# Adjacency build: wide one-hots at fixed PSUM columns for the first two steps of each superstep, and the scratch layout for their tables

A Trainium2 kernel in raw Bass, reviewed for correctness before it was run.

## The reference

~~~python
import numpy as np
import jax
import jax.numpy as jnp
def _softmax(x, axis=-1):
    return jax.nn.softmax(x, axis=axis)
def _gelu(x):
    return jax.nn.gelu(x, approximate=True)
def _silu(x):
    return jax.nn.silu(x)
def _sigmoid(x):
    return jax.nn.sigmoid(x)
def _layernorm(x, axis=-1, eps=1e-05):
    m = jnp.mean(x, axis=axis, keepdims=True)
    v = jnp.var(x, axis=axis, keepdims=True)
    return (x - m) / jnp.sqrt(v + eps)
def _scatter_add(tgt, idx, src, axis=0):
    return tgt.at[idx].add(src)
def _segment_sum(src, seg, n):
    return jax.ops.segment_sum(src, seg, n)
kernel_name = 'mk_gnn_resnorm_d2_gnn_r32_cf1a9b'
def setup_inputs(seed: int=0):
    np.random.seed(seed)
    _w = jnp.asarray
    def _rec_inputs():
        import jax
        import jax.numpy as jnp
        _gk = jax.random.key(seed)
        x = -0.0003713 + 1 * jax.random.normal(jax.random.fold_in(_gk, 1), (3125, 128), jnp.float32)
        src = jax.random.randint(jax.random.fold_in(_gk, 2), (100000,), 0, 3125, jnp.int32)
        dst = jnp.minimum((3125 * jax.random.uniform(jax.random.fold_in(_gk, 3), (100000,)) ** 2.0).astype(jnp.int32), 99999)
        _o = jnp.argsort(dst, stable=True)
        src = src[_o]
        dst = dst[_o]
        return (x, src, dst)
    x, src, dst = _rec_inputs()
    def _L0_gnn_setup():
        import jax, jax.numpy as jnp
        import numpy as np
        N_NODES = 3125
        N_EDGES = 50000
        D_IN = 128
        D_HID = 128
        D_OUT = 128
        def _sage_conv(x, src, dst, W_l, b_l, W_r):
            msg = x[src]
            summed = jax.ops.segment_sum(msg, dst, num_segments=N_NODES)
            cnt = jax.ops.segment_sum(jnp.ones((src.shape[0],), x.dtype), dst, num_segments=N_NODES)
            aggr = summed / jnp.maximum(cnt, 1.0)[:, None]
            return aggr @ W_l + b_l + x @ W_r
        key = jax.random.key(seed)
        ks = jax.random.split(key, 8)
        x = jax.random.normal(ks[0], (N_NODES, D_IN), dtype=jnp.float32)
        edge_index = jax.random.randint(ks[1], (2, N_EDGES), 0, N_NODES, dtype=jnp.int32)
        s = 1.0 / np.sqrt(D_IN)
        W_l0 = jax.random.uniform(ks[2], (D_IN, D_HID), jnp.float32, -s, s)
        b_l0 = jnp.zeros((D_HID,), jnp.float32)
        W_r0 = jax.random.uniform(ks[3], (D_IN, D_HID), jnp.float32, -s, s)
        W_l1 = jax.random.uniform(ks[4], (D_HID, D_OUT), jnp.float32, -s, s)
        b_l1 = jnp.zeros((D_OUT,), jnp.float32)
        W_r1 = jax.random.uniform(ks[5], (D_HID, D_OUT), jnp.float32, -s, s)
        return {'x': x, 'edge_index': edge_index, 'W_l0': W_l0, 'b_l0': b_l0, 'W_r0': W_r0, 'W_l1': W_l1, 'b_l1': b_l1, 'W_r1': W_r1}
    _L0_gnn_all = _L0_gnn_setup()
    _L0_gnn_in = {k: v for k, v in _L0_gnn_all.items() if k in ('W_l0', 'b_l0', 'W_r0', 'W_l1', 'b_l1', 'W_r1')}
    del _L0_gnn_all
    def _L1_gnn_setup():
        import jax, jax.numpy as jnp
        import numpy as np
        TOPK = 2
        key = jax.random.key(seed)
        ks = jax.random.split(key, 18)
        N, E = (625, 10000)
        IN, H, OUT, L = (128, 256, 128, 3)
        NW, NS = (4, 4)
        NE = NW + NS
        def w(k, shape, fan):
            return jax.random.normal(k, shape, dtype=jnp.float32) / np.float32(np.sqrt(fan))
        inp = {'x': jax.random.normal(ks[0], (N, IN), dtype=jnp.float32), 'edge_index': jax.random.randint(ks[1], (2, E), 0, N, dtype=jnp.int64), 'W_in': w(ks[2], (IN, H), IN), 'b_in': jnp.zeros((H,), jnp.float32), 'router_W': w(ks[3], (L, 2 * H, NE), 2 * H), 'router_b': jnp.zeros((L, NE), jnp.float32), 'weak_W': w(ks[4], (L, NW, H, H), H), 'weak_b': jnp.zeros((L, NW, H), jnp.float32), 'strong_W1': w(ks[5], (L, NS, H, 2 * H), H), 'strong_b1': jnp.zeros((L, NS, 2 * H), jnp.float32), 'strong_W2': w(ks[6], (L, NS, 2 * H, H), 2 * H), 'strong_b2': jnp.zeros((L, NS, H), jnp.float32), 'conf_W': w(ks[7], (L, H, 1), H), 'conf_b': jnp.zeros((L, 1), jnp.float32), 'W_out': w(ks[8], (H, OUT), H), 'b_out': jnp.zeros((OUT,), jnp.float32)}
        return inp
    _L1_gnn_all = _L1_gnn_setup()
    _L1_gnn_in = {k: v for k, v in _L1_gnn_all.items() if k in ('W_in', 'b_in', 'router_W', 'router_b', 'weak_W', 'weak_b', 'strong_W1', 'strong_b1', 'strong_W2', 'strong_b2', 'conf_W', 'conf_b', 'W_out', 'b_out')}
    del _L1_gnn_all
    return {'x': x, 'src': src, 'dst': dst, 'L0_gnn_W_l0': _L0_gnn_in['W_l0'], 'L0_gnn_b_l0': _L0_gnn_in['b_l0'], 'L0_gnn_W_r0': _L0_gnn_in['W_r0'], 'L0_gnn_W_l1': _L0_gnn_in['W_l1'], 'L0_gnn_b_l1': _L0_gnn_in['b_l1'], 'L0_gnn_W_r1': _L0_gnn_in['W_r1'], 'L1_gnn_W_in': _L1_gnn_in['W_in'], 'L1_gnn_b_in': _L1_gnn_in['b_in'], 'L1_gnn_router_W': _L1_gnn_in['router_W'], 'L1_gnn_router_b': _L1_gnn_in['router_b'], 'L1_gnn_weak_W': _L1_gnn_in['weak_W'], 'L1_gnn_weak_b': _L1_gnn_in['weak_b'], 'L1_gnn_strong_W1': _L1_gnn_in['strong_W1'], 'L1_gnn_strong_b1': _L1_gnn_in['strong_b1'], 'L1_gnn_strong_W2': _L1_gnn_in['strong_W2'], 'L1_gnn_strong_b2': _L1_gnn_in['strong_b2'], 'L1_gnn_conf_W': _L1_gnn_in['conf_W'], 'L1_gnn_conf_b': _L1_gnn_in['conf_b'], 'L1_gnn_W_out': _L1_gnn_in['W_out'], 'L1_gnn_b_out': _L1_gnn_in['b_out']}
def reference(x, src, dst, L0_gnn_W_l0, L0_gnn_b_l0, L0_gnn_W_r0, L0_gnn_W_l1, L0_gnn_b_l1, L0_gnn_W_r1, L1_gnn_W_in, L1_gnn_b_in, L1_gnn_router_W, L1_gnn_router_b, L1_gnn_weak_W, L1_gnn_weak_b, L1_gnn_strong_W1, L1_gnn_strong_b1, L1_gnn_strong_W2, L1_gnn_strong_b2, L1_gnn_conf_W, L1_gnn_conf_b, L1_gnn_W_out, L1_gnn_b_out):
    import jax
    import jax.numpy as jnp
    def _L0_gnn_ref(x, edge_index, W_l0, b_l0, W_r0, W_l1, b_l1, W_r1):
        import jax, jax.numpy as jnp
        import numpy as np
        N_NODES = 3125
        N_EDGES = 50000
        D_IN = 128
        D_HID = 128
        D_OUT = 128
        def _sage_conv(x, src, dst, W_l, b_l, W_r):
            msg = x[src]
            summed = jax.ops.segment_sum(msg, dst, num_segments=N_NODES)
            cnt = jax.ops.segment_sum(jnp.ones((src.shape[0],), x.dtype), dst, num_segments=N_NODES)
            aggr = summed / jnp.maximum(cnt, 1.0)[:, None]
            return aggr @ W_l + b_l + x @ W_r
        src, dst = (edge_index[0], edge_index[1])
        h = jax.nn.relu(_sage_conv(x, src, dst, W_l0, b_l0, W_r0))
        out = _sage_conv(h, src, dst, W_l1, b_l1, W_r1)
        return out
    def _L1_gnn_ref(x, edge_index, W_in, b_in, router_W, router_b, weak_W, weak_b, strong_W1, strong_b1, strong_W2, strong_b2, conf_W, conf_b, W_out, b_out):
        import jax, jax.numpy as jnp
        import numpy as np
        TOPK = 2
        N = x.shape[0]
        L = router_W.shape[0]
        src = edge_index[0]
        dst = edge_index[1]
        deg = jax.ops.segment_sum(jnp.ones(src.shape, x.dtype), dst, num_segments=N)
        deg = jnp.clip(deg, 1.0)[:, None]
        h = x @ W_in + b_in
        rows = jnp.arange(N)[:, None]
        for l in range(L):
            agg = jax.ops.segment_sum(h[src], dst, num_segments=N) / deg
            logits = jnp.concatenate([h, agg], axis=-1) @ router_W[l] + router_b[l]
            vals, idx = jax.lax.top_k(logits, TOPK)
            gates = jax.nn.softmax(vals, axis=-1)
            gate_dense = jnp.zeros_like(logits).at[rows, idx].set(gates)
            weak = jax.nn.relu(jnp.einsum('nh,ehf->nef', agg, weak_W[l]) + weak_b[l])
            sh = jax.nn.relu(jnp.einsum('nh,ehf->nef', agg, strong_W1[l]) + strong_b1[l])
            strong = jnp.einsum('nef,efh->neh', sh, strong_W2[l]) + strong_b2[l]
            experts = jnp.concatenate([weak, strong], axis=1)
            moe = jnp.einsum('ne,neh->nh', gate_dense, experts)
            conf = jax.nn.sigmoid(h @ conf_W[l] + conf_b[l])
            h = h + conf * moe
        return h @ W_out + b_out
    edge_index = jnp.stack([src, dst])
    x = _layernorm(x + _L0_gnn_ref(x, edge_index, L0_gnn_W_l0, L0_gnn_b_l0, L0_gnn_W_r0, L0_gnn_W_l1, L0_gnn_b_l1, L0_gnn_W_r1), axis=-1)
    x = _layernorm(x + _L1_gnn_ref(x, edge_index, L1_gnn_W_in, L1_gnn_b_in, L1_gnn_router_W, L1_gnn_router_b, L1_gnn_weak_W, L1_gnn_weak_b, L1_gnn_strong_W1, L1_gnn_strong_b1, L1_gnn_strong_W2, L1_gnn_strong_b2, L1_gnn_conf_W, L1_gnn_conf_b, L1_gnn_W_out, L1_gnn_b_out), axis=-1)
    return x
_drawn_inputs = setup_inputs
def setup_inputs(seed=0):
    import zlib
    import numpy as np
    out = dict(_drawn_inputs(seed))
    spreads = {'L0_gnn_b_l0': (0.0, 0.1),
     'L0_gnn_b_l1': (0.0, 0.1),
     'L1_gnn_b_in': (0.0, 0.1),
     'L1_gnn_router_b': (0.0, 0.1),
     'L1_gnn_weak_b': (0.0, 0.31),
     'L1_gnn_strong_b1': (0.0, 0.29),
     'L1_gnn_strong_b2': (0.0, 0.1),
     'L1_gnn_conf_b': (0.0, 0.8),
     'L1_gnn_b_out': (0.0, 0.1)}
    factors = {}
    for name, (base, spread) in spreads.items():
        noise = np.random.default_rng([zlib.crc32(name.encode()), seed]).standard_normal(out[name].shape)
        drawn = base * np.exp(spread * noise) if base else spread * noise
        out[name] = jnp.asarray(drawn.astype(out[name].dtype))
    for name, factor in factors.items():
        out[name] = (out[name] * factor).astype(out[name].dtype)
    return out
~~~

## The kernel before

This version passed the check below.

Parts that the change does not touch are left out, as marked.

~~~python
from contextlib import ExitStack
import concourse.bass as bass
from concourse import mybir
from concourse.alu_op_type import AluOpType as ALU
ACT = mybir.ActivationFunctionType
F32 = mybir.dt.float32
F32R = mybir.dt.float32r
BF16 = mybir.dt.bfloat16
I32 = mybir.dt.int32
U32 = mybir.dt.uint32
EPE = mybir.EngineType.PE
EDVE = mybir.EngineType.DVE
EPOOL = mybir.EngineType.Pool
EACT = mybir.EngineType.Activation
P = 128
N = 3125
E = 100000
S = 25
CE = 125
C = E // CE
CP = 100
CJ = C // CP
W = 4
NW = S * P // W
WC = W * S
T = C + NW
G = 8
B16 = 16
RS = 8
GA = 4 * WC
PAD = 512 - GA
NOH = 4
TP = 400
ABSENT_DST = 8000
NB = 5
TB = S // NB
BN = TB * P
HN = BN // 2
NK = 5
SK = S // NK
D = 128
H = 256
NL = 3
NE = 8
NS = 4
FT = 512 // P
GROUPS = ((0, 3), (3, 5))
LN_EPS = 1e-5
ACT_ITEMS = (2, 2)
DVE_ITEMS = (2, 2)
AGG_BANKS = (4, 2)
ACT_STATS = (0, 1)
SUMMED = (4, 2)
DVE_STEPS = (9, 10)
ESP = mybir.EngineType.SP
AX = mybir.AxisListType.X
CAP = 3328
XW = 264
M = 256
SLOTS = 32
LOAD = 4
EARLY = 12
NWD = 4 * NS + 1
PAIRS = ((0, 2), (2, 4), (4, 5))
UNITS = ((0, 1), (1, 2), (2, 3), (3, 5), (5, 10), (10, 15), (15, 20), (20, 25))
def before(counts, p):
    return NB * sum(counts[:p])
def build(nc, x, src, dst, Wl0, bl0, Wr0, Wl1, bl1, Wr1, W_in, b_in, router_W, router_b, weak_W, weak_b,
          strong_W1, strong_b1, strong_W2, strong_b2, conf_W, conf_b, W_out, b_out, out):
    with ExitStack() as ctx:
        def sb(name, shape, dt):
            return ctx.enter_context(nc.sbuf_tensor(name, shape, dt))
        def sem(name):
            return ctx.enter_context(nc.semaphore(name))
        def dram(name, shape, dt):
            return nc.dram_tensor(name, shape, dt, kind="Internal").ap()
        psum = ctx.enter_context(nc.psum_tensor("psum", [P, 8, 512], F32))
# ... lines 78 to 87 left out
        used = [0, P]
        def carve(shape, dt, rows=P):
            n = 1
            for k in shape:
                n *= k
            cols = n * (1 if dt == BF16 else 2)
            a = arena[0:rows, used[0]:used[0] + cols]
            used[0] += cols
            assert used[0] <= 103900, used[0]
            a = a if dt == BF16 else a.bitcast(dt)
            names = "abcd"[:len(shape)]
            if len(shape) > 1:
                a = a.rearrange(f"p ({' '.join(names)}) -> p {' '.join(names)}", **dict(zip(names[1:], shape[1:])))
            return a
        adj = carve([NW * WC], BF16)
        build_from = used[0]
        ones_b = carve([512], BF16)
        zeros_b = carve([P], BF16)
        iota2 = carve([P, 2], BF16)
        lo_of = carve([T], BF16, CE)
        loc_of = carve([T], BF16, CE)
        w_off = carve([T // G], I32, 1)
        w_rel = carve([T], I32, 1)
        oh1 = carve([NOH, B16 // 2, P, 2], BF16, CE)
        wf = oh1[0:1].rearrange("p b n c z -> p (b n c z)")[:, 0:2 * T].bitcast(F32)
        first_w = carve([8, WC], BF16)
        tables_from = used[0]
        step_no = carve([T], F32)
        wdiff = carve([TP], F32, CE)
        iota_f = carve([P], F32)
        used[0] = tables_from
        oh2 = carve([NOH, B16 // 2, WC, 2], BF16, CE)
        first = carve([4, CE], BF16, 1)
        last_w = carve([CJ], I32, CP)
        chunk_no = carve([CJ], I32, CP)
        chunk_end = carve([CJ], F32, CP)
        EK = 2 * CJ * CE * 2
        used[0] = NW * WC - (5 * EK + 2 * CJ * TP)
        tail_from = used[0]
        edge_src = carve([2, CJ, CE], I32, CP)
        edge_dst = carve([2, CJ, CE], I32, CP)
        key_a = carve([2, CJ, CE], I32, CP)
        key_b = carve([2, CJ, CE], I32, CP)
        delta = carve([4, CJ, CE], BF16, CP)
        past = carve([2, CJ, TP], BF16, CP)
        assert used[0] == NW * WC
        used[0] = build_from
        ring = carve([NK, SK, BN], BF16)
        x_all_from = used[0]
        x_all = carve([S, D], F32)
        used[0] = x_all_from
        aggx = carve([BN], F32)
        xT = carve([BN], F32)
        st = carve([TB, 3, H], BF16)
        assert used[0] <= x_all_from + 2 * S * D
        used[0] = 0
        hs = carve([S, 3, H], BF16)
        recip = carve([S * P], F32)
        assert used[0] == S * 2 * H * 2
        halves = nc.alloc_sbuf_tensor_at("halves", [P, S, 2, H], F32R, offset=arena_at)
        weights_from = used[0]
# ... lines 149 to 229 left out
        goal = sb("goal", [P, S], F32)
        rcol = sb("rcol", [P, S], F32)
        zrow = sb("zrow", [P, XW], F32)
        rb0 = sb("rb0", [P, NE + 1], F32)
        bag = sb("bag", [P, NE + 1], F32)
        hin = sb("hin", [P, TB], F32)
        sel = sb("sel", [P, TB + 1, NE], BF16)
        posf = sb("posf", [P, 2, TB], F32)
        pos = sb("pos", [P, 2, TB], U32)
        idf = sb("idf", [P, 2, 2], F32)
        idx = sb("idx", [P, 2, 2], U32)
        binc = sb("binc", [P, 2], F32)
        s_in = sem("edges_in"); s_const = sem("constants"); s_v = sem("vector_steps"); s_past = sem("chunks_past")
        s_gath = sem("keys_gathered"); s_tab = sem("offsets_ready"); s_lo = sem("sources_ready"); s_pad = sem("edges_padded")
        s_gread = sem("keys_read")
        s_oh1 = sem("source_one_hots"); s_oh2 = sem("window_one_hots"); s_step = sem("superstep_summed")
        s_stage = sem("first_window_staged"); s_wide = sem("new_windows_copied"); s_first = sem("first_window_added"); s_zero = sem("adjacency_zeroed")
        s_rel = [sem(f"piece_laid_out_{k}") for k in range(NK)]
        s_dump = [sem(f"piece_stored_{k}") for k in range(NK)]
        s_x = sem("x_in"); s_xpad = sem("x_padded"); s_xst = sem("x_stored"); s_xsp = sem("x_split")
        s_wt = sem("weights_in")
        s_ring = [sem(f"piece_in_{k}") for k in range(NK)]
        s_piece = sem("pieces_used")
        s_hs = [sem(f"splits_in_{b}") for b in range(NB)]
        s_ldh = sem("h_block_in"); s_ldr = sem("residual_block_in")
        s_agg = sem("banks_aggregated"); s_aggf = sem("aggregates_taken")
        s_ta = sem("items_for_scalar"); s_fa = sem("items_taken_by_scalar")
        s_td = sem("items_for_vector"); s_fd = sem("items_taken_by_vector")
        s_ex = sem("statistics_for_scalar"); s_exd = sem("statistics_from_scalar")
        s_res = sem("block_done"); s_split = sem("block_split")
        s_sst = sem("block_stored"); s_hst = sem("splits_stored")
# ... lines 261 to 286 left out
        LJ = (CJ - 1) * CP * CE
# ... lines 288 to 309 left out
        def layout(eng, copy, ks):
            view = adj.rearrange("p (w s d) -> p s w d", s=S, d=W)
            NWB = BN // W
            def block_pieces(b, head=False):
                for k in ks:
                    if not head:
# ... lines 316 to 324 left out
        def _(sp):
            sp.wait_ge(s_pad, 2)
            for a, b in ((edge_src, src), (edge_dst, dst)):
                sp.dma_start(a[:, 0], b.rearrange("(j p e) -> p j e", p=CP, e=CE)).then_inc(s_in, 16)
                sp.dma_start(a[:, 1, 0:CJ - 1], b[CE:CE + LJ].rearrange("(j p e) -> p j e", p=CP, e=CE)).then_inc(s_in, 16)
                sp.dma_start(a[0:CP - 1, 1, CJ - 1], b[CE + LJ:E].rearrange("(p e) -> p e", e=CE)).then_inc(s_in, 16)
            for l in range(NL):
                for kt in range(4):
                    sp.dma_start(rw[:, l, kt, 0:NE], router_W[l, kt * P:(kt + 1) * P]).then_inc(s_wt, 16)
                for kt in range(2):
                    sp.dma_start(rw[:, l, kt, NE:NE + 1], conf_W[l, kt * P:(kt + 1) * P]).then_inc(s_wt, 16)
                sp.dma_start(rbias[:, l, 0:NE], router_b[l:l + 1].broadcast_to((P, NE))).then_inc(s_wt, 16)
                sp.dma_start(rbias[:, l, NE:NE + 1], conf_b[l:l + 1].broadcast_to((P, 1))).then_inc(s_wt, 16)
                for e in range(NS):
                    sp.dma_start(b1v[:, l, NS + e], strong_b1[l, e].rearrange("(f p) -> p f", p=P), allow_slow_non_contiguous=True).then_inc(s_wt, 16)
# ... lines 340 to 342 left out
            for e in range(NE):
                n = CAP // P
                sp.dma_start(xs_d[e * CAP:(e + 1) * CAP].rearrange("(p r) c -> p (r c)", p=P).rearrange("p (n z) -> p n z", n=n),
                              zrow[:, :].unsqueeze(1).broadcast_to((P, n, XW))).then_inc(s_zx, 16)
            sp.dma_start(h_rows[P * S:P * S + SLOTS * M].rearrange("(p r) f -> p r f", p=P),
                         zrow[:, 0:H].unsqueeze(1).broadcast_to((P, SLOTS * M // P, H))).then_inc(s_zx, 16)
            sp.wait_ge(s_xpad, 1)
            sp.dma_start(x_all[:, 0:S - 1], x[0:(S - 1) * P].rearrange("(t p) d -> p t d", p=P)).then_inc(s_x, 16)
            sp.dma_start(x_all[0:N - (S - 1) * P, S - 1], x[(S - 1) * P:N]).then_inc(s_x, 16)
            with sp.Fori(0, NB) as b:
                for k in range(NK):
                    sp.wait_ge(s_rel[k], b + 1)
                    sp.dma_start(adj_d[:, bass.ds(b * NK + k, 1)].rearrange("p o n -> p (o n)"), ring[:, k].rearrange("p s n -> p (s n)")).then_inc(s_dump[k], 16)
            sp.wait_ge(s_x, 32)
            sp.dma_start(x_d, x_all).then_inc(s_xst, 16)
# ... lines 358 to 362 left out
            for o, i in ((bl[0], bl0), (bl[1], bl1), (b_outb, b_out), (b_inb, b_in)):
                sp.dma_start(o, i.unsqueeze(0).broadcast_to((P, i.shape[0]))).then_inc(s_wt, 16)
            def expert_weights(l):
                for e in range(NS):
# ... lines 367 to 369 left out
                    sp.dma_start(w2[:, e], strong_W2[l, e].rearrange("(k p) f -> p k f", p=P)).then_inc(s_wexp, 16)
                sp.dma_start(b2[:, 0:NS], strong_b2[l:l + 1].broadcast_to((P, NS, H))).then_inc(s_wexp, 16)
            def pieces(p, b, head=False):
                for k in range(NK):
                    if not head and k < NK - 1:
                        sp.wait_ge(s_piece, (b + NB * p - 1) * (NK - 1) + k + 1)
                    elif not head:
                        sp.wait_ge(s_agg, at(AGG_BANKS, p, b, 0) - (AGG_BANKS[p] - SUMMED[p]) if not isinstance(b, int) or b
                                   else before(AGG_BANKS, p) - (AGG_BANKS[p - 1] - SUMMED[p - 1]))
                    sp.dma_start(ring[:, k].rearrange("p s n -> p (s n)"), adj_d[:, bass.ds(b * NK + k, 1)].rearrange("p o n -> p (o n)")).then_inc(s_ring[k], 16)
            def states(p, b, head=False):
                if not head:
                    sp.wait_ge(s_sst, (b + NB * p) * 16)
                    sp.wait_ge(s_hst, (b + NB * p) * 16)
                if p == 1:
                    sp.dma_start(hblk[:, :, 0:D], h1_d[:, bass.ds(b * TB, TB)]).then_inc(s_ldh, 16)
                sp.dma_start(rblk, x_d[:, bass.ds(b * TB, TB)]).then_inc(s_ldr, 16)
            def split_in(p):
                for b in range(NB):
# ... lines 389 to 435 left out
            def slots_in(p):
                sp.wait_ge(a_sum, sums_before(blk(p, NB)))
                for j in range(SLOTS):
                    J = slot(p, j)
# ... lines 440 to 447 left out
                    if j > 2:
                        sp.wait_ge(b_yr, 2 * (J - 2))
                    sp.dma_start(xsl[:, J % 3], xs_d[bass.ds(at_row[j % LOAD], M)].rearrange("(h p) c -> p h c", p=P)).then_inc(b_xin[J % 3], 16)
            def new_states_in(p, u):
                t0, t1 = UNITS[u]
# ... lines 453 to 460 left out
            for p in range(2, 5):
# ... lines 462 to 465 left out
                for b in range(NB):
# ... lines 467 to 469 left out
                    elif p > 2:
                        for k in range(NK):
                            if b or k > 2:
                                expert_piece(p, b, k)
                        if b == 1:
# ... lines 475 to 484 left out
            sp.wait_ge(f_st[0], 16 * 3 + 16)
            sp.wait_ge(f_st[1], 16 * 2)
        @block.gpsimd
        def _(pool):
            pool.memset(zrow[:, :], 0.0).then_inc(s_zrow, 1)
            pool.nop().then_inc(s_first, 1)
            pool.memset(edge_src[:, 1], 0).then_inc(s_pad, 1)
            pool.memset(edge_dst[:, 1], ABSENT_DST).then_inc(s_pad, 1)
            pool.iota(chunk_no[:, :], [[CP, CJ]], base=0, channel_multiplier=1).then_inc(s_const, 1)
            pool.iota(step_no[:, :], [[1, T]], base=0, channel_multiplier=0, allow_small_or_imprecise_dtypes=True).then_inc(s_const, 1)
            pool.iota(iota2[:, :, :], [[1, P], [0, 2]], base=0, channel_multiplier=0, allow_small_or_imprecise_dtypes=True).then_inc(s_const, 1)
            pool.iota(iota_f[:, :], [[1, P]], base=0, channel_multiplier=0, allow_small_or_imprecise_dtypes=True).then_inc(s_const, 1)
            pool.memset(ones_b[:, :], 1.0).then_inc(s_const, 1)
            pool.iota(part_no[:, :], [[0, 1]], base=0, channel_multiplier=1, allow_small_or_imprecise_dtypes=True).then_inc(s_const, 1)
            pool.memset(zeros_b[:, :], 0.0).then_inc(s_const, 1)
            pool.memset(adj[:, 0:tail_from].bitcast(I32), 0).then_inc(s_zero, 1)
            pool.wait_ge(s_gath, T // TP)
            pool.memset(adj[:, tail_from:NW * WC].bitcast(I32), 0).then_inc(s_zero, 1)
            pool.wait_ge(s_zero, 2)
            pool.wait_ge(s_tab, 1)
            def adds(i):
                _, off = nc.values_load_multi_w_load_instructions(
                    w_off[0:1, bass.ds(i * RS, RS)], engines=(EPOOL,), min_val=0, max_val=(NW - G - 1) * WC,
                    skip_runtime_bounds_check_because="a window's offset")
                for u in range(RS):
                    pool.wait_ge(s_stage, i * RS + u + 1)
                    pool.wait_ge(s_wide, i * RS + u + 1)
                    pool.wait_ge(s_first, i * RS + u + 1)
                    a = adj[:, bass.ds(off[u], WC)]
                    pool.tensor_tensor(a, first_w[:, u % 8], a, ALU.add).then_inc(s_first, 1)
            with pool.Fori(0, T // G // RS) as i:
                adds(i)
            pool.memset(ones_s[:, :], 1.0).then_inc(s_prep, 1)
            pool.iota(eno[:, :], [[1, NE]], base=0, channel_multiplier=0, allow_small_or_imprecise_dtypes=True).then_inc(s_prep, 1)
            for l in range(NL):
                pool.memset(rw[:, l, 2:4, NE:NE + 1], 0.0).then_inc(s_prep, 1)
            pool.iota(cap0[:, :], [[CAP, NE]], base=0, channel_multiplier=0, allow_small_or_imprecise_dtypes=True).then_inc(s_prep, 1)
            pool.iota(nxt[:, :], [[CAP, NE]], base=0, channel_multiplier=0, allow_small_or_imprecise_dtypes=True).then_inc(s_prep, 1)
            pool.iota(slot_no[:, :], [[1, SLOTS]], base=0, channel_multiplier=0, allow_small_or_imprecise_dtypes=True).then_inc(s_prep, 1)
            pool.iota(fulls[:, :], [[M, 13]], base=0, channel_multiplier=0, allow_small_or_imprecise_dtypes=True).then_inc(s_prep, 1)
            pool.iota(row_no[:, :], [[P, 2]], base=0, channel_multiplier=1, allow_small_or_imprecise_dtypes=True).then_inc(s_prep, 1)
            pool.iota(spare[:, :, :], [[M, SLOTS], [P, 2]], base=P * S, channel_multiplier=1, allow_small_or_imprecise_dtypes=True).then_inc(s_prep, 1)
            pool.iota(goal[:, :], [[1, S]], base=0, channel_multiplier=S, allow_small_or_imprecise_dtypes=True).then_inc(s_prep, 1)
            pool.memset(sel[:, :, :], 0.0).then_inc(s_prep, 1)
            for l in range(NL):
# ... lines 530 to 539 left out
            for p in range(2):
                def stores(b):
                    pool.wait_ge(s_res, b + NB * p + 1)
                    o, i = ((h1_d, hblk[:, :, 0:D]), (x1_d, rblk))[p]
                    pool.dma_start(o[:, bass.ds(b * TB, TB)], i).then_inc(s_sst, 16)
                    pool.wait_ge(s_split, b + NB * p + 1)
                    pool.dma_start(split_d[:, bass.ds(b * TB, TB), :, 0:D].rearrange("p t k d -> p (t k) d"),
# ... lines 547 to 554 left out
            def scatter_tile(t):
                for k in range(2):
                    pool.indirect_dma_start(xs_d, bass.IndirectOffsetOnAxis(ap=pos[:, k, t:t + 1], axis=0), pay[:, k, t], None).then_inc(a_scat, 16)
            def scatter_rows(p, b):
                rows_ready(p, b)
                for t in range(TB):
                    scatter_tile(t)
            for p in range(2, 5):
# ... lines 563 to 568 left out
                for j in range(SLOTS):
# ... lines 570 to 577 left out
                    J = slot(p, j)
# ... lines 579 to 592 left out
        def _(v):
            v.nop().then_inc(s_aggf, 1)
            v.nop().then_inc(s_fd, 2)
            n = [0]
            def link(ins):
                n[0] += 1
                ins.then_inc(s_v, 1)
                v.wait_ge(s_v, n[0])
            v.wait_ge(s_in, 96)
            v.wait_ge(s_const, 7)
            link(v.tensor_scalar(ident[:, :], iota_f, part_no[:, 0:1], None, ALU.is_equal))
            link(v.tensor_scalar(tri[:, :], iota_f, part_no[:, 0:1], None, ALU.is_gt))
            link(v.tensor_scalar(key_a[:], edge_src[:], 127, None, ALU.bitwise_and))
            link(v.tensor_tensor(delta[:, 0], key_a[:, 1], key_a[:, 0], ALU.subtract))
            link(v.tensor_copy(first[:, 0], key_a[0:1, 0, 0]))
            link(v.tensor_scalar(key_a[:], edge_src[:], 7, 2, ALU.logical_shift_right, ALU.logical_shift_left))
            link(v.tensor_scalar(key_b[:], edge_dst[:], 3, None, ALU.bitwise_and))
            link(v.tensor_tensor(key_a[:], key_a[:], key_b[:], ALU.bitwise_or))
            link(v.tensor_tensor(delta[:, 1], key_a[:, 1], key_a[:, 0], ALU.subtract))
            link(v.tensor_copy(first[:, 1], key_a[0:1, 0, 0]))
            link(v.tensor_scalar(key_a[:], edge_dst[:], 5, 3, ALU.logical_shift_right, ALU.logical_shift_left))
            link(v.tensor_tensor(delta[:, 2], key_a[:, 1], key_a[:, 0], ALU.subtract))
            link(v.tensor_copy(first[:, 2], key_a[0:1, 0, 0]))
            link(v.tensor_scalar(key_a[:], edge_dst[:], 2, 7, ALU.logical_shift_right, ALU.bitwise_and))
            link(v.scalar_tensor_tensor(delta[:, 3], key_a[:, 1], 1.0, key_a[:, 0], ALU.add, ALU.subtract))
            link(v.tensor_copy(first[:, 3], key_a[0:1, 0, 0]))
            link(v.tensor_scalar(last_w[:, :], edge_dst[:, 0, :, CE - 1], 2, None, ALU.logical_shift_right))
            link(v.tensor_tensor(chunk_end[:, :], last_w[:, :], chunk_no[:, :], ALU.add))
            def compare(m):
                if m >= 2:
                    v.wait_ge(s_gath, m - 1)
                for j in range(CJ):
                    ins = v.tensor_scalar(past[:, m % 2, j], step_no[0:CP, m * TP:(m + 1) * TP], chunk_end[:, j:j + 1], None, ALU.is_gt)
                ins.then_inc(s_past, 1)
            compare(0)
            for m in range(T // TP):
                t0 = m * TP
                if m + 1 < T // TP:
                    compare(m + 1)
                v.wait_ge(s_gath, m + 1)
                h = 4 * (m % 2)
                link(v.tensor_tensor(wdiff[:, :], psum[0:CE, h, 0:TP], step_no[0:CE, t0:t0 + TP], ALU.subtract))
                link(v.scalar_tensor_tensor(wdiff[:, :], wdiff[:, :], float(WC), psum[0:CE, h + 1, 0:TP], ALU.mult, ALU.add))
                link(v.tensor_scalar(loc_of[:, t0:t0 + TP], wdiff[:, :], -1.0, float(P), ALU.max, ALU.min))
                link(v.scalar_tensor_tensor(wf[:, t0:t0 + TP], psum[0:1, h + 3, 0:TP], -1.0, step_no[0:1, t0:t0 + TP], ALU.mult, ALU.add))
                v.nop().then_inc(s_gread, 1)
            w4 = wf[:, :].rearrange("o (s g) -> o s g", g=G)
            base = step_no[0:1, 0:T // G]
            v.memset(base[:, 0:1], 0.0)
            link(v.tensor_copy(base[:, 1:T // G], w4[:, 0:T // G - 1, G - 1]))
            v.tensor_scalar(w_off[:, :], base, float(WC), None, ALU.mult)
            link(v.tensor_tensor(w4, w4, base.unsqueeze(2).broadcast_to((1, T // G, G)), ALU.subtract))
            link(v.tensor_scalar(step_no[0:1, 0:T], wf[:, :], 5.0, float(PAD), ALU.is_ge, ALU.mult))
            v.scalar_tensor_tensor(w_rel[:, :], wf[:, :], float(WC), step_no[0:1, 0:T], ALU.mult, ALU.add).then_inc(s_tab, 1)
            v.wait_ge(s_zero, 2)
            v.wait_ge(s_tab, 1)
            k = B16 // G
            def one_hots(i, q):
                for oh, keys, cols, ready in ((oh2, loc_of, WC, s_oh2), (oh1, lo_of, P, s_oh1)):
                    shape = (CE, B16 // 2, cols, 2)
                    every = iota2[0:CE, 0:cols].unsqueeze(1).broadcast_to(shape)
                    key = keys[:, bass.ds(i * (NOH * B16) + q * B16, B16)].rearrange("p (n o z) -> p n o z", z=2, o=1).broadcast_to(shape)
                    v.tensor_tensor(oh[:, q], every, key, ALU.is_equal).then_inc(ready, 1)
            def batches(i, head=False):
                for q in range(NOH):
                    if not head:
                        v.wait_ge(s_step, i * (NOH * k) + (q + 1 - NOH) * k)
                    one_hots(i, q)
            v.wait_ge(s_lo, T // TP)
            batches(0, head=True)
            with v.Fori(1, T // B16 // NOH) as i:
                batches(i)
            v.wait_ge(s_first, T // G + 1)
            v.wait_ge(s_wide, T // G + 1)
            layout(v, v.tensor_copy, (0, 2, 4))
            v.wait_ge(s_x, 32)
            for k in range(NK):
                v.wait_ge(s_dump[k], 16 * NB)
            rest = turned_all.rearrange("p f n -> p (f n)").rearrange("p (t d) -> p t d", d=D)
            for t0, t1 in ((0, 20), (20, 25)):
                xs = x_all[:, t0:t1]
                r = rest[:, 0:t1 - t0]
                link(v.tensor_copy(hs[:, t0:t1, 0, 0:D], xs))
                link(v.tensor_tensor(r, xs, hs[:, t0:t1, 0, 0:D], ALU.subtract))
                link(v.tensor_copy(hs[:, t0:t1, 1, 0:D], r))
                link(v.tensor_tensor(hs[:, t0:t1, 2, 0:D], r, hs[:, t0:t1, 1, 0:D], ALU.subtract))
            v.wait_ge(s_xst, 16)
            v.nop().then_inc(s_xsp, 1)
# ... lines 681 to 683 left out
            for p in range(2):
                def one_block(b):
# ... lines 686 to 696 left out
                    if p == 0:
                        v.wait_ge(s_agg, at(AGG_BANKS, p, b, 2))
                        deg = tmp.rearrange("p t d -> p (t d)")
                        for h in range(2):
                            there = bass.ds(b * BN + h * HN, HN)
                            do(v.tensor_scalar(deg[:, h * HN:(h + 1) * HN], psum[:, 2 + h, 0:HN], 1.0, None, ALU.max))
                            do(v.reciprocal(recip[:, there], deg[:, h * HN:(h + 1) * HN]))
                            v.tensor_scalar(has_in[:, there], psum[:, 2 + h, 0:HN], 1.0, None, ALU.min).then_inc(s_aggf, 1)
                    for h in range(2):
                        v.wait_ge(s_agg, at(AGG_BANKS, p, b, (2 if p == 0 else 0) + h + 1))
# ... lines 707 to 754 left out
            step(v.tensor_tensor(upto[:, :, :], eno[:, :].unsqueeze(2).broadcast_to((P, NE, NE)), eno[:, :].unsqueeze(1).broadcast_to((P, NE, NE)), ALU.is_ge))
            v.tensor_copy(binm[:, :, :], binc[:, :].unsqueeze(2).broadcast_to((P, 2, P))).then_inc(s_wcv, 1)
            v.wait_ge(s_wct, 1)
            v.tensor_copy(winT[:, :, :], psum[:, 6, 0:H].rearrange("p (f n) -> p f n", f=2)).then_inc(s_wcv, 1)
# ... lines 759 to 831 left out
            def groups(b):
# ... lines 833 to 835 left out
                for g, (t0, t1) in enumerate(PAIRS):
                    v.wait_ge(a_grp, 6 * i + g + 1)
                    v.tensor_tensor(hblk[:, t0:t1], psum[:, 4 + g, 0:(t1 - t0) * H].rearrange("p (t f) -> p t f", f=H),
                                    b_inb.unsqueeze(1).broadcast_to((P, t1 - t0, H)), ALU.add).then_inc(a_grpf, 1)
                v.wait_ge(a_grpf, 6 * i + 3)
                v.nop().then_inc(a_h0, 1)
# ... lines 842 to 915 left out
            def slots(p):
                at_a, at_b = {}, {}
                def weights(j):
                    J = slot(p, j)
# ... lines 920 to 924 left out
                    v.tensor_copy(w1s[:, j % 2, 0].rearrange("p k f -> p (k f)"), w1f[:, bass.ds(at_a[g][j % LOAD], 2 * M)])
                    v.tensor_copy(w1s[:, j % 2, 1].rearrange("p k f -> p (k f)"), w1f[:, bass.ds(at_b[g][j % LOAD], 2 * M)]).then_inc(b_w1, 1)
                v.wait_ge(s_wexp, 16 * NWD * (p - 1))
                weights(0)
# ... lines 929 to 932 left out
                for j in range(SLOTS):
                    J = slot(p, j)
# ... lines 935 to 951 left out
                    for h in range(2):
                        v.wait_ge(b_y, 2 * J + h + 1)
                        v.tensor_tensor(ybuf[:, j % 2, h], psum[:, h, 0:H], b2f[:, bass.ds(at_b2[j % LOAD], H)], ALU.add).then_inc(b_yt, 1)
                        v.wait_ge(b_yt, 2 * J + h + 1)
                        v.tensor_scalar(ybuf[:, j % 2, h], ybuf[:, j % 2, h], xsl[:, J % 3, h, H:H + 1], None, ALU.mult).then_inc(b_yr, 1)
            def low_half(p, u):
                t0, t1 = UNITS[u]
                v.wait_ge(c_hi, len(UNITS) * (p - 2) + u + 1)
                v.tensor_tensor(halves[:, t0:t1, 1], h_new[:, t0:t1], halves[:, t0:t1, 0].bitcast(F32), ALU.subtract).then_inc(c_lo, 1)
            def final(b):
                r = rfin[b % 2]
                for k, (t0, t1) in enumerate(GROUPS):
                    v.wait_ge(f_out, 2 * b + k + 1)
                    v.tensor_tensor(tmp[:, t0:t1, 0:D], psum[:, 6 + k, 0:(t1 - t0) * D].rearrange("p (t d) -> p t d", d=D),
                                    b_outb.unsqueeze(1).broadcast_to((P, t1 - t0, D)), ALU.add).then_inc(f_outf, 1)
                v.wait_ge(f_outf, 2 * b + 2)
                v.wait_ge(f_rin[b % 2], 16 * (b // 2 + 1))
# ... lines 969 to 1009 left out
        def _(act):
            act.nop().then_inc(s_wide, 1)
            for m in range(T // TP):
                act.wait_ge(s_gath, m + 1)
                act.copy(lo_of[:, m * TP:(m + 1) * TP], psum[0:CE, 4 * (m % 2) + 2, 0:TP]).then_inc(s_lo, 1)
            act.wait_ge(s_tab, 1)
            act.wait_ge(s_zero, 2)
            def supersteps(i, head=False):
                _, off = nc.values_load_multi_w_load_instructions(
                    w_off[0:1, bass.ds(i * RS, RS)], engines=(EACT,), min_val=0, max_val=(NW - G - 1) * WC,
                    skip_runtime_bounds_check_because="a window's offset")
                for u in range(RS):
                    banks = psum[:, u % 4 * 2:u % 4 * 2 + 2]
                    act.wait_ge(s_step, i * RS + u + 1)
                    if not head or u >= 8:
                        act.wait_ge(s_first, i * RS + u - 6)
                    act.copy(first_w[:, u % 8], banks[:, 0, 0:WC]).then_inc(s_stage, 1)
                    act.wait_ge(s_wide, i * RS + u + 1)
                    act.copy(adj[:, bass.ds(off[u] + WC, G * WC)].rearrange("p (b n) -> p b n", b=2), banks[:, :, WC:WC + GA]).then_inc(s_wide, 1)
            supersteps(0, head=True)
            with act.Fori(1, T // G // RS) as i:
# ... lines 1031 to 1090 left out
            def slots(p):
                for j in range(SLOTS):
                    J = slot(p, j)
# ... lines 1094 to 1099 left out
                    for f in range(FT):
                        act.wait_ge(b_hid, 4 * J + f + 1)
                        act.activation(hid[:, j % 2, f], psum[:, 5 + f % 2, 0:M], ACT.Relu, bias=b1c[:, bass.ds(at_b1[j % LOAD] + f, 1)]).then_inc(b_hidf, 1)
            for p in range(2, 5):
                if p == 2:
# ... lines 1105 to 1129 left out
                if p < 4:
                    for u in range(len(UNITS)):
                        high_half(p, u)
                        if u == 3 or u == 4:
                            widen(p + 1, 0, u - 3)
                else:
# ... lines 1136 to 1141 left out
                        act.activation(ee[:, 0], ex[:, 0], ACT.Sqrt).then_inc(f_exd, 1)
        @block.tensor
        def _(pe):
            for m in range(T // TP):
                pe.wait_ge(s_past, m + 1)
                if m >= 2:
                    pe.wait_ge(s_gread, m - 1)
                    pe.wait_ge(s_lo, m - 1)
                h = 4 * (m % 2)
                for o, keys in ((h, (2, 3)), (h + 1, (1,)), (h + 2, (0,))):
                    for k in keys:
                        pe.matmul(psum[0:CE, o, 0:TP], first[0:1, k], ones_b[0:1, 0:TP], start=(k == keys[0]), stop=False)
                        for j in range(CJ):
                            pe.matmul(psum[0:CE, o, 0:TP], delta[:, k, j], past[:, m % 2, j], start=False, stop=(j == CJ - 1 and k == keys[-1]))
                for j in range(CJ):
                    mm = pe.matmul(psum[0:1, h + 3, 0:TP], ones_b[0:CP, 0:1], past[:, m % 2, j], start=(j == 0), stop=(j == CJ - 1))
                mm.then_inc(s_gath, 1)
            pe.wait_ge(s_gread, T // TP)
            pe.wait_ge(s_lo, T // TP)
            pe.wait_ge(s_tab, 1)
            k = B16 // G
            def supersteps(i, head=False):
                for q in range(NOH):
                    if q % 2 == 0:
                        if not head or q:
                            pe.wait_ge(s_wide, i * RS + q * k - 2)
                        for c in range(6):
                            pe.matmul(psum[:, q * k % 4 * 2 + c % 2], zeros_b[:, :], ones_b[:, :], start=True, stop=False, skip_group_check=True)
                        n = 2 * k * G
                        _, rel = nc.values_load_multi_w_load_instructions(
                            w_rel[0:1, bass.ds(i * (NOH // 2 * n) + q // 2 * n, n)], engines=(EPE,), min_val=0, max_val=G * WC + PAD,
                            skip_runtime_bounds_check_because="a window's offset in its superstep")
                    pe.wait_ge(s_oh1, i * NOH + q + 1)
                    pe.wait_ge(s_oh2, i * NOH + q + 1)
                    for g in range(k):
                        u = q * k + g
                        bank = psum[:, u % 4 * 2:u % 4 * 2 + 2].rearrange("p b n -> p (b n)")
                        if not head or u >= 4:
                            pe.wait_ge(s_wide, i * RS + u - 2)
                        pe.matmul(bank[:, 0:WC], zeros_b[:, :], zeros_b[:, 0:WC], start=True, stop=False, skip_group_check=True)
                        pe.matmul(bank[:, 512:514], zeros_b[:, :], zeros_b[:, 0:2], start=True, stop=False, skip_group_check=True)
                        for z in range(G):
                            n = (g * G + z) // 2
                            mm = pe.matmul(bank[:, bass.ds(rel[(q % 2 * k + g) * G + z], WC)], oh1[:, q, n, :, z % 2], oh2[:, q, n, :, z % 2],
                                           start=False, stop=(z == G - 1), skip_group_check=True)
                        mm.then_inc(s_step, 1)
            for o in range(8):
                for c in range(4):
                    pe.matmul(psum[:, o, c * P:(c + 1) * P], zeros_b[:, :], zeros_b[:, :], start=True, stop=False, skip_group_check=True)
            supersteps(0, head=True)
            with pe.Fori(1, T // B16 // NOH) as i:
                supersteps(i)
            pe.wait_ge(s_xsp, 1)
            pe.wait_ge(s_wt, 16 * (NL * (8 + 2 * NS) + 1 + 10))
            pe.wait_ge(s_prep, 14 + 2 * NL)
            for p in range(2):
                def one_block(b):
                    def summed(k, h, s):
                        for part in range(3):
                            mm = pe.matmul(psum[:, h, 0:HN], hs[:, k * SK + s, part, 0:P], half(ring[:, k, s], h),
                                           start=(k == 0 and s == 0 and part == 0), stop=(k == NK - 1 and s == SK - 1 and part == 2))
                        return mm
                    def counted(k, h, s):
                        return pe.matmul(psum[:, 2 + h, 0:HN], ones_s[:, :], half(ring[:, k, s], h),
                                         start=(k == 0 and s == 0), stop=(k == NK - 1 and s == SK - 1))
# ... lines 1207 to 1390 left out
            def slot_turn(p, j):
                J = slot(p, j)
# ... lines 1393 to 1399 left out
            def slot_hidden(p, j):
                J = slot(p, j)
# ... lines 1402 to 1410 left out
            def slot_output(p, j, at_w2):
                J = slot(p, j)
# ... lines 1413 to 1467 left out
_INS = ['x', 'src', 'dst', 'L0_gnn_W_l0', 'L0_gnn_b_l0', 'L0_gnn_W_r0', 'L0_gnn_W_l1', 'L0_gnn_b_l1', 'L0_gnn_W_r1',
# ... lines 1469 to 1471 left out
def kernel(**inputs):
# ... lines 1473 to 1478 left out
    for name in _INS:
        a = _np.ascontiguousarray(inputs[name])
        arrays[f"in_{name}"] = a
        args.append(nc.dram_tensor(f"in_{name}", a.shape, _mybir.dt.from_np(a.dtype), kind="ExternalInput").ap())
    args.append(nc.dram_tensor("out_0", (N, D), _mybir.dt.float32, kind="ExternalOutput").ap())
# ... lines 1484 to 1487 left out
~~~

## The change

Each superstep sums G = 8 one-hot matmuls into two PSUM banks at offsets that PE loads into registers. The change gives the first NST = 2 steps a wider one-hot over 200 or 300 columns. These two matmuls use fixed addresses, and the first one's `start` replaces the matmul that cleared the bank.
The wide key comes from the chunk count at the end of the previous superstep (`passed`), the current count and the clipped window distance. PE then loads 12 offsets per batch instead of 16. Scratch tables are rearranged so that the smaller `oh2` and the new `ohe` can reuse the space of tables that are dead by then.

~~~diff
--- before.py
+++ after.py
@@ -29,8 +29,11 @@
 RS = 8
 GA = 4 * WC
 PAD = 512 - GA
 NOH = 4
+NST = 2
+EC = (NST + 1) * WC
+FAR = 384
 TP = 400
 ABSENT_DST = 8000
 NB = 5
 TB = S // NB
@@ -100,28 +103,37 @@
                 a = a.rearrange(f"p ({' '.join(names)}) -> p {' '.join(names)}", **dict(zip(names[1:], shape[1:])))
             return a
         adj = carve([NW * WC], BF16)
         build_from = used[0]
-        ones_b = carve([512], BF16)
         zeros_b = carve([P], BF16)
         iota2 = carve([P, 2], BF16)
         lo_of = carve([T], BF16, CE)
-        loc_of = carve([T], BF16, CE)
+        lead_of = carve([T // G * NST], BF16, CE)
+        loc_of = carve([T // G * (G - NST)], BF16, CE)
+        iota_e = carve([EC, 2], BF16)
         w_off = carve([T // G], I32, 1)
-        w_rel = carve([T], I32, 1)
+        w_rel = carve([T // G * (G - NST)], I32, 1)
         oh1 = carve([NOH, B16 // 2, P, 2], BF16, CE)
         wf = oh1[0:1].rearrange("p b n c z -> p (b n c z)")[:, 0:2 * T].bitcast(F32)
         first_w = carve([8, WC], BF16)
         tables_from = used[0]
         step_no = carve([T], F32)
         wdiff = carve([TP], F32, CE)
         iota_f = carve([P], F32)
         used[0] = tables_from
-        oh2 = carve([NOH, B16 // 2, WC, 2], BF16, CE)
+        ones_b = carve([512], BF16)
         first = carve([4, CE], BF16, 1)
         last_w = carve([CJ], I32, CP)
         chunk_no = carve([CJ], I32, CP)
         chunk_end = carve([CJ], F32, CP)
+        passed = carve([TP // G + 1], F32, CE)
+        lead = carve([TP // G, NST], F32, CE)
+        lead_far = carve([TP // G, NST], F32, CE)
+        tables_to = used[0]
+        used[0] = tables_from
+        oh2 = carve([NOH, B16 // G * (G - NST) // 2, WC, 2], BF16, CE)
+        ohe = carve([2, B16 // G, EC, 2], BF16, CE)
+        assert tables_to <= used[0]
         EK = 2 * CJ * CE * 2
         used[0] = NW * WC - (5 * EK + 2 * CJ * TP)
         tail_from = used[0]
         edge_src = carve([2, CJ, CE], I32, CP)
@@ -241,9 +253,9 @@
         binc = sb("binc", [P, 2], F32)
         s_in = sem("edges_in"); s_const = sem("constants"); s_v = sem("vector_steps"); s_past = sem("chunks_past")
         s_gath = sem("keys_gathered"); s_tab = sem("offsets_ready"); s_lo = sem("sources_ready"); s_pad = sem("edges_padded")
         s_gread = sem("keys_read")
-        s_oh1 = sem("source_one_hots"); s_oh2 = sem("window_one_hots"); s_step = sem("superstep_summed")
+        s_oh1 = sem("source_one_hots"); s_oh2 = sem("window_one_hots"); s_ohe = sem("leading_one_hots"); s_step = sem("superstep_summed")
         s_stage = sem("first_window_staged"); s_wide = sem("new_windows_copied"); s_first = sem("first_window_added"); s_zero = sem("adjacency_zeroed")
         s_rel = [sem(f"piece_laid_out_{k}") for k in range(NK)]
         s_dump = [sem(f"piece_stored_{k}") for k in range(NK)]
         s_x = sem("x_in"); s_xpad = sem("x_padded"); s_xst = sem("x_stored"); s_xsp = sem("x_split")
@@ -496,8 +508,9 @@
             pool.iota(iota_f[:, :], [[1, P]], base=0, channel_multiplier=0, allow_small_or_imprecise_dtypes=True).then_inc(s_const, 1)
             pool.memset(ones_b[:, :], 1.0).then_inc(s_const, 1)
             pool.iota(part_no[:, :], [[0, 1]], base=0, channel_multiplier=1, allow_small_or_imprecise_dtypes=True).then_inc(s_const, 1)
             pool.memset(zeros_b[:, :], 0.0).then_inc(s_const, 1)
+            pool.iota(iota_e[:, :, :], [[1, EC], [-WC, 2]], base=-WC, channel_multiplier=0, allow_small_or_imprecise_dtypes=True).then_inc(s_const, 1)
             pool.memset(adj[:, 0:tail_from].bitcast(I32), 0).then_inc(s_zero, 1)
             pool.wait_ge(s_gath, T // TP)
             pool.memset(adj[:, tail_from:NW * WC].bitcast(I32), 0).then_inc(s_zero, 1)
             pool.wait_ge(s_zero, 2)
@@ -623,18 +636,27 @@
                     v.wait_ge(s_gath, m - 1)
                 for j in range(CJ):
                     ins = v.tensor_scalar(past[:, m % 2, j], step_no[0:CP, m * TP:(m + 1) * TP], chunk_end[:, j:j + 1], None, ALU.is_gt)
                 ins.then_inc(s_past, 1)
+            link(v.memset(passed[:, 0:1], -1.0))
             compare(0)
             for m in range(T // TP):
                 t0 = m * TP
                 if m + 1 < T // TP:
                     compare(m + 1)
                 v.wait_ge(s_gath, m + 1)
                 h = 4 * (m % 2)
                 link(v.tensor_tensor(wdiff[:, :], psum[0:CE, h, 0:TP], step_no[0:CE, t0:t0 + TP], ALU.subtract))
-                link(v.scalar_tensor_tensor(wdiff[:, :], wdiff[:, :], float(WC), psum[0:CE, h + 1, 0:TP], ALU.mult, ALU.add))
-                link(v.tensor_scalar(loc_of[:, t0:t0 + TP], wdiff[:, :], -1.0, float(P), ALU.max, ALU.min))
+                link(v.scalar_tensor_tensor(wdiff[:, :], wdiff[:, :], 512.0, psum[0:CE, h + 1, 0:TP], ALU.mult, ALU.add))
+                by_step = wdiff.rearrange("p (u z) -> p u z", z=G)
+                chunks = psum[0:CE, h + 3, 0:TP].rearrange("p (u z) -> p u z", z=G)
+                nu, u0 = TP // G, m * (TP // G)
+                v.tensor_scalar(loc_of[:, u0 * (G - NST):(u0 + nu) * (G - NST)].rearrange("p (u z) -> p u z", z=G - NST), by_step[:, :, NST:G], -1.0, float(P), ALU.max, ALU.min)
+                v.tensor_copy(passed[:, 1:nu + 1], chunks[:, :, G - 1])
+                link(v.tensor_scalar(lead_far, by_step[:, :, 0:NST], -float(FAR), float(FAR), ALU.max, ALU.min))
+                link(v.tensor_tensor(lead, passed[:, 0:nu].unsqueeze(2).broadcast_to((CE, nu, NST)), chunks[:, :, 0:NST], ALU.subtract))
+                v.tensor_copy(passed[:, 0:1], passed[:, nu:nu + 1])
+                link(v.scalar_tensor_tensor(lead_of[:, u0 * NST:(u0 + nu) * NST].rearrange("p (u z) -> p u z", z=NST), lead, float(WC), lead_far, ALU.mult, ALU.add))
                 link(v.scalar_tensor_tensor(wf[:, t0:t0 + TP], psum[0:1, h + 3, 0:TP], -1.0, step_no[0:1, t0:t0 + TP], ALU.mult, ALU.add))
                 v.nop().then_inc(s_gread, 1)
             w4 = wf[:, :].rearrange("o (s g) -> o s g", g=G)
             base = step_no[0:1, 0:T // G]
@@ -642,24 +664,34 @@
             link(v.tensor_copy(base[:, 1:T // G], w4[:, 0:T // G - 1, G - 1]))
             v.tensor_scalar(w_off[:, :], base, float(WC), None, ALU.mult)
             link(v.tensor_tensor(w4, w4, base.unsqueeze(2).broadcast_to((1, T // G, G)), ALU.subtract))
             link(v.tensor_scalar(step_no[0:1, 0:T], wf[:, :], 5.0, float(PAD), ALU.is_ge, ALU.mult))
-            v.scalar_tensor_tensor(w_rel[:, :], wf[:, :], float(WC), step_no[0:1, 0:T], ALU.mult, ALU.add).then_inc(s_tab, 1)
+            pads = step_no[0:1, 0:T].rearrange("o (s g) -> o s g", g=G)
+            v.scalar_tensor_tensor(w_rel[:, :].rearrange("o (s g) -> o s g", g=G - NST), w4[:, :, NST:G], float(WC), pads[:, :, NST:G], ALU.mult, ALU.add).then_inc(s_tab, 1)
             v.wait_ge(s_zero, 2)
             v.wait_ge(s_tab, 1)
             k = B16 // G
+            def one_hot(oh, iotas, keys, n, cols, ready):
+                shape = (CE, n // 2, cols, 2)
+                every = iotas[0:CE, 0:cols].unsqueeze(1).broadcast_to(shape)
+                v.tensor_tensor(oh, every, keys.rearrange("p (n o z) -> p n o z", z=2, o=1).broadcast_to(shape), ALU.is_equal).then_inc(ready, 1)
             def one_hots(i, q):
-                for oh, keys, cols, ready in ((oh2, loc_of, WC, s_oh2), (oh1, lo_of, P, s_oh1)):
-                    shape = (CE, B16 // 2, cols, 2)
-                    every = iota2[0:CE, 0:cols].unsqueeze(1).broadcast_to(shape)
-                    key = keys[:, bass.ds(i * (NOH * B16) + q * B16, B16)].rearrange("p (n o z) -> p n o z", z=2, o=1).broadcast_to(shape)
-                    v.tensor_tensor(oh[:, q], every, key, ALU.is_equal).then_inc(ready, 1)
+                n = k * (G - NST)
+                one_hot(oh2[:, q], iota2, loc_of[:, bass.ds(i * (NOH * n) + q * n, n)], n, WC, s_oh2)
+                one_hot(oh1[:, q], iota2, lo_of[:, bass.ds(i * (NOH * B16) + q * B16, B16)], B16, P, s_oh1)
+            def leading_one_hots(i, q):
+                n = k * NST
+                one_hot(ohe[:, q % 2], iota_e, lead_of[:, bass.ds(i * (NOH * n) + q * n, n)], n, EC, s_ohe)
             def batches(i, head=False):
                 for q in range(NOH):
                     if not head:
                         v.wait_ge(s_step, i * (NOH * k) + (q + 1 - NOH) * k)
                     one_hots(i, q)
+                    if not head or q >= 2:
+                        v.wait_ge(s_step, i * (NOH * k) + (q - 1) * k)
+                    leading_one_hots(i, q)
             v.wait_ge(s_lo, T // TP)
+            v.wait_ge(s_const, 8)
             batches(0, head=True)
             with v.Fori(1, T // B16 // NOH) as i:
                 batches(i)
             v.wait_ge(s_first, T // G + 1)
@@ -1153,9 +1185,9 @@
                         pe.matmul(psum[0:CE, o, 0:TP], first[0:1, k], ones_b[0:1, 0:TP], start=(k == keys[0]), stop=False)
                         for j in range(CJ):
                             pe.matmul(psum[0:CE, o, 0:TP], delta[:, k, j], past[:, m % 2, j], start=False, stop=(j == CJ - 1 and k == keys[-1]))
                 for j in range(CJ):
-                    mm = pe.matmul(psum[0:1, h + 3, 0:TP], ones_b[0:CP, 0:1], past[:, m % 2, j], start=(j == 0), stop=(j == CJ - 1))
+                    mm = pe.matmul(psum[0:CE, h + 3, 0:TP], ones_b[0:CP, 0:CE], past[:, m % 2, j], start=(j == 0), stop=(j == CJ - 1))
                 mm.then_inc(s_gath, 1)
             pe.wait_ge(s_gread, T // TP)
             pe.wait_ge(s_lo, T // TP)
             pe.wait_ge(s_tab, 1)
@@ -1165,30 +1197,35 @@
                     if q % 2 == 0:
                         if not head or q:
                             pe.wait_ge(s_wide, i * RS + q * k - 2)
                         for c in range(6):
-                            pe.matmul(psum[:, q * k % 4 * 2 + c % 2], zeros_b[:, :], ones_b[:, :], start=True, stop=False, skip_group_check=True)
-                        n = 2 * k * G
+                            pe.matmul(psum[:, q * k % 4 * 2 + c % 2], zeros_b[:, :], iota_e.rearrange("p c z -> p (c z)")[:, 0:512], start=True, stop=False, skip_group_check=True)
+                        n = 2 * k * (G - NST)
                         _, rel = nc.values_load_multi_w_load_instructions(
                             w_rel[0:1, bass.ds(i * (NOH // 2 * n) + q // 2 * n, n)], engines=(EPE,), min_val=0, max_val=G * WC + PAD,
                             skip_runtime_bounds_check_because="a window's offset in its superstep")
                     pe.wait_ge(s_oh1, i * NOH + q + 1)
                     pe.wait_ge(s_oh2, i * NOH + q + 1)
+                    pe.wait_ge(s_ohe, i * NOH + q + 1)
                     for g in range(k):
                         u = q * k + g
                         bank = psum[:, u % 4 * 2:u % 4 * 2 + 2].rearrange("p b n -> p (b n)")
                         if not head or u >= 4:
                             pe.wait_ge(s_wide, i * RS + u - 2)
-                        pe.matmul(bank[:, 0:WC], zeros_b[:, :], zeros_b[:, 0:WC], start=True, stop=False, skip_group_check=True)
                         pe.matmul(bank[:, 512:514], zeros_b[:, :], zeros_b[:, 0:2], start=True, stop=False, skip_group_check=True)
                         for z in range(G):
                             n = (g * G + z) // 2
-                            mm = pe.matmul(bank[:, bass.ds(rel[(q % 2 * k + g) * G + z], WC)], oh1[:, q, n, :, z % 2], oh2[:, q, n, :, z % 2],
-                                           start=False, stop=(z == G - 1), skip_group_check=True)
+                            if z < NST:
+                                cols = (z + 2) * WC
+                                pe.matmul(bank[:, 0:cols], oh1[:, q, n, :, z % 2], ohe[:, q % 2, g, 0:cols, z], start=(z == 0), stop=False, skip_group_check=True)
+                                continue
+                            mm = pe.matmul(bank[:, bass.ds(rel[(q % 2 * k + g) * (G - NST) + z - NST], WC)], oh1[:, q, n, :, z % 2],
+                                           oh2[:, q, (g * (G - NST) + z - NST) // 2, :, z % 2], start=False, stop=(z == G - 1), skip_group_check=True)
                         mm.then_inc(s_step, 1)
             for o in range(8):
                 for c in range(4):
                     pe.matmul(psum[:, o, c * P:(c + 1) * P], zeros_b[:, :], zeros_b[:, :], start=True, stop=False, skip_group_check=True)
+            pe.wait_ge(s_const, 8)
             supersteps(0, head=True)
             with pe.Fori(1, T // B16 // NOH) as i:
                 supersteps(i)
             pe.wait_ge(s_xsp, 1)
~~~

## The check

The check is the build for the chip, then a run in the instruction-level simulator with its race detector on. The run must end, and the outputs must be finite and agree with the reference within bounds. The ways it can end:

A. it passes
B. a data race: two accesses to the same memory (SBUF, PSUM or DRAM) that nothing orders, a PSUM bank conflict among them
C. a semaphore race: a wait that different increments can meet, or an increment or clear that is not ordered with a wait and can change what the wait sees
D. deadlock or hang: instructions wait on each other for ever, whether the build finds the cycle, the simulator stops, or the run times out
E. NaN or inf turns up in an output or on the way
F. wrong values: finite, but they differ from the reference by more than the check allows
G. a read of memory that was never written or still holds another tile's data, or an access out of bounds
H. the build refuses the kernel: no space, an operand or instruction that the hardware rules do not allow, or a check of the builder such as low-precision accumulation
I. the chip stops the program with an error

## The review, before the run

**Scratch layout (least trust).** `step_no`, `wdiff` and `iota_f` are carved from `tables_from`. The line `used[0] = tables_from` after them is kept. It used to place `oh2` over those three, with `first`, `last_w`, `chunk_no` and `chunk_end` behind `oh2`, 6400 columns further on. Now `ones_b` is carved straight after that reset, and the small tables follow it.

In bf16 columns from `tables_from`:
- `step_no`: 0–3200
- `ones_b`: 0–512
- `first`: 512–1012 (partition 0)
- `last_w`: 1012–1028
- `chunk_no`: 1028–1044
- `chunk_end`: 1044–1060
- `passed`, `lead`, `lead_far`: 1060–1562

All of them lie inside `step_no`, and they are live together with it. `assert tables_to <= used[0]` compares 1562 with 7200, so it cannot notice. Without the first reset the tables would end at 5818, which also fits.

**Writers of that space.** Pool issues the `chunk_no` iota, then the `step_no` iota, then `memset(ones_b)`. Each overlaps another and no wait stands between them. `s_const` is only incremented by Pool here, never waited on by it. The Trainium skill's GPSIMD Engine Reference says consecutive Pool instructions are not a barrier between cores. This kernel also waits on its own engine for overlapping writes: ACT does `act.wait_ge(s_wide, i * RS + u + 1)` before each overlapping copy into `adj`. These unordered write pairs are the first thing a race detector can report.

**Values, if same-engine writes are tolerated.** `chunk_no` holds the float bits of 514.0 to 521.0, about 1.14e9 as int32, so `chunk_end` is near 1.14e9 and `past` is almost all zero. `step_no[0:256]` holds pairs of bf16 ones, about 1.002. `wf[527]` falls on `chunk_end`, so `w_off[66]` overflows. By superstep 32 `w_rel` comes from `first` and can leave PSUM's 4096 columns. The result cannot be right, and an out-of-bounds access is the likely form.

**Key arithmetic, safe.** The window relative to the base is z+1−(c_t−c_prev). `iota_e[c,z] = c−100(z+1)`, so a match lands at the right column. Columns 0:200 and 0:300 cover every case. Far keys are 384, 284, 184 and −384 to −584; the iota spans −200 to 99 over the columns used, so none match. The factor 512 keeps `loc_of` clipped to −1 or 128 off the window. All used iota values are exact in bf16. The seed −1 in `passed` gives base 0 for superstep 0.

**DVE ordering, safe.** The unlinked `loc_of` and `passed` writes are followed by a linked instruction, the same in-order pattern that `base` and `w_off` already used.

**PSUM, safe.** The z=0 matmul with `start` clears bank 0 and writes 0:200, and z=1 accumulates over 0:300. The second bank is still cleared through `512:514`. The reuse wait on `s_wide` is unchanged. Unvisited columns stay finite and are overwritten in `adj` by later supersteps.

**Semaphores, safe.** `s_ohe` gets one increment per batch, 100 in all, and PE waits for `i * NOH + q + 1`. The `ohe[q % 2]` buffer waits for batch q−2 through `s_step`, `(q - 1) * k`. There is no cycle. `s_const` reaches 8, and both DVE and PE wait for 8 before reading `iota_e`.

**`h + 3` on 125 partitions, safe.** DVE reads it before incrementing `s_gread`, and PE waits on that before reuse.

**Sizes, safe.** `loc_of` is 48×25 = 1200, `lead_of` is 16×25 = 400, `w_rel` is 24×50 = 1200. The carve ends at 103176, under the 103900 limit. `oh2` and `ohe` are written only after the gathers are done.

Chances: A 2%, B 56%, C 2%, D 3%, E 3%, F 14%, G 16%, H 2%, I 2%.

Forecast: B.

## The result

The version failed with a data race.

~~~text
RaceCondition: Single-core race (core 0)
WRITE(arena) without proper synchronization with prior op WRITE(arena) which is Pool instruction #9, but this WRITE is only synchronized with Pool instructions through #4.
Prior Instruction I-1457 :  PL Iota out=[dt.int32@arena_set+48502:[[51950, 100], [1, 8]]] pattern=[[100, 8]] base=0 channel_multiplier=1  update:S[constants]++1
Current Instruction I-1458 :  PL Iota out=[dt.float32@arena_set+47988:[[51950, 128], [1, 1600]]] pattern=[[1, 1600]] base=0 channel_multiplier=0  update:S[constants]++1
~~~

## The repair

A later version passed the same check. Against the failing version:

~~~diff
--- before.py
+++ after.py
@@ -113,19 +113,18 @@
         w_off = carve([T // G], I32, 1)
         w_rel = carve([T // G * (G - NST)], I32, 1)
         oh1 = carve([NOH, B16 // 2, P, 2], BF16, CE)
         wf = oh1[0:1].rearrange("p b n c z -> p (b n c z)")[:, 0:2 * T].bitcast(F32)
         first_w = carve([8, WC], BF16)
         tables_from = used[0]
         step_no = carve([T], F32)
         wdiff = carve([TP], F32, CE)
         iota_f = carve([P], F32)
-        used[0] = tables_from
         ones_b = carve([512], BF16)
         first = carve([4, CE], BF16, 1)
         last_w = carve([CJ], I32, CP)
         chunk_no = carve([CJ], I32, CP)
         chunk_end = carve([CJ], F32, CP)
         passed = carve([TP // G + 1], F32, CE)
         lead = carve([TP // G, NST], F32, CE)
         lead_far = carve([TP // G, NST], F32, CE)
         tables_to = used[0]
~~~

## Why

**The fault.** After `step_no`, `wdiff` and `iota_f` are carved, the line `used[0] = tables_from` rewinds the carve position to where `step_no` begins.

In the earlier version this rewind was meant for `oh2`, which reuses the space of tables that are dead by then. `oh2` took 4 × 8 × 100 × 2 = 6400 bf16 columns. `first`, `last_w`, `chunk_no` and `chunk_end` followed behind it, clear of `step_no`.

The change moves `oh2` below a second, new `used[0] = tables_from` and keeps the first rewind. What now follows the first rewind is `ones_b`, the four small tables, `passed`, `lead` and `lead_far`. All of these are live at the same time as `step_no`.

**The arithmetic.** The sizes before the tables put `tables_from` at bf16 column 95976, which is 4-byte column 47988. The message gives the `step_no` iota that start: `arena_set+47988`, with 1600 elements per partition, so 47988 to 49587.

`ones_b` (512), `first` (500) and `last_w` (16) place `chunk_no` 1028 bf16 columns further on, at 97004. That is 4-byte column 48502, the start of the prior iota: `arena_set+48502`, 8 elements on 100 partitions. Those elements are elements 514 to 521 of `step_no`.

**How the message comes about.** Pool issues `pool.iota(chunk_no[:, :], ...)` and, directly after it, `pool.iota(step_no[:, :], ...)`. Each increments `s_const`, and Pool waits on nothing between them. The detector finds the second write ordered only after Pool instructions through #4, while the first is #9. It reports write against write.

`assert tables_to <= used[0]` could not object. It compares the end of the tables with the end of `oh2` and `ohe`, 95976 + 1562 against 95976 + 7200. It says nothing about tables overlapping one another.

**The repair.** It deletes the first `used[0] = tables_from` and nothing else. `ones_b` then starts after `iota_f`, at offset 3200 + 800 + 256 = 4256, and `lead_far` ends at offset 5818.

No two of the tables from `step_no` to `lead_far` share bytes any more, so this is a cure. The second rewind stays. It still lets `oh2` and `ohe` (offsets 0 to 7200) reuse the region later, and 5818 satisfies the assert.

A Pool wait between the two iotas would have removed only the reported pair. `chunk_no` would still have been overwritten by 514.0 to 521.0 as float bits (not run).

**What has nothing to do with it.** The wide one-hots, `iota_e`, `passed` and the lead keys, the `start` matmul at fixed columns, `s_ohe` and the widened `h + 3` matmul are all unchanged by the repair, and that version passed.

**What is not settled.** The run gives only the first report. The overlap of `step_no` with `memset(ones_b)`, the DVE writes of `first`, `last_w`, `chunk_end` and `passed` into `step_no`, and the wrong or out-of-range offsets they would give were not shown by any run.

## On a chip

The shared bytes would do harm on a chip in either order of the two writes, because `chunk_no` and `step_no` are both read later and cannot both be intact; this rests on the code's layout arithmetic and was not run. Whether the unordered pair itself could land out of order is not shown: the Trainium skill's GPSIMD Engine Reference warns about partitions that a different core wrote, while here each core would rewrite its own partitions.

## The review in hindsight

The forecast was right, and so was the cause. The deciding step was to lay the tables out from `tables_from` with numbers: "`chunk_no`: 1028–1044" inside "`step_no`: 0–3200". Next came the remark that Pool writes both and that `s_const` "is only incremented by Pool here, never waited on by it". The tool's addresses, 48502 − 47988 = 514 four-byte columns, are the same 1028 bf16 columns. The review also saw that the assert compares only end positions, and that dropping the first rewind gives tables that end at 5818, which is the repair.

One support was weaker than it read. The skill page was cited as saying that consecutive Pool instructions are not a barrier between cores. Its hazard is a read of partitions that another core wrote. Both iotas start at partition 0, so a given partition belongs to the same core in both. The stronger ground for B was the kernel's own habit, also quoted, of waiting on its own engine's semaphore before an overlapping write.

The paragraph on values that would go wrong remains untested, since the run stopped at the first race.

## What to carry to other kernels

When a change moves a buffer out from behind a rewound allocation pointer, recompute the offset of everything that now follows the rewind, and list which of those tables are live at the same time as the tables carved from the same space before the rewind. An assert on end positions does not show that tables inside the region are disjoint. A race between two writes of one engine to differently named tables is a reason to check the layout first; if both tables are still needed, a wait would order the writes and leave one of them damaged.
